# A change to a kernel

A Trainium2 kernel in raw Bass for eight cores. Each change is traced through the code before it is run; then its result is given, and at the end why.

## The inputs

The reference program's inputs, by name, type and shape, before any split over the cores:

~~~text
x: float32 [16, 128, 256]
ctx_2048: float32 [16, 128, 256]
L0_ffn_gate_w: float32 [8, 256]
L0_ffn_gate_b: float32 [8]
L0_ffn_w1: float32 [8, 512, 256]
L0_ffn_b1: float32 [8, 512]
L0_ffn_w2: float32 [8, 256, 256]
L0_ffn_b2: float32 [8, 256]
L1_xattn_Wh: float32 [2, 128, 128]
L1_xattn_wg_w: float32 [256, 256]
L1_xattn_wo_w: float32 [256, 256]
L1_xattn_gn_gamma: float32 [256]
L1_xattn_gn_beta: float32 [256]
L1_ffn_router_w: float32 [2048, 256]
L1_ffn_router_b: float32 [2048]
L1_ffn_expert_w: float32 [8, 256, 256]
L1_ffn_expert_b: float32 [8, 256]
L2_xattn_Wq: float32 [256, 256]
L2_xattn_bq: float32 [256]
L2_xattn_Wkv: float32 [256, 512]
L2_xattn_bkv: float32 [512]
L2_xattn_Wp: float32 [256, 256]
L2_xattn_bp: float32 [256]
L2_ffn_gate_w: float32 [1024, 256]
L2_ffn_gate_b: float32 [1024]
L2_ffn_val_w: float32 [1024, 256]
L2_ffn_val_b: float32 [1024]
L2_ffn_out_w: float32 [256, 1024]
L2_ffn_out_b: float32 [256]
L3_xattn_Wq: float32 [256, 2048]
L3_xattn_Wk: float32 [256, 512]
L3_xattn_Wv: float32 [256, 512]
L3_xattn_Wo: float32 [2048, 256]
L3_xattn_q_norm_w: float32 [128]
L3_xattn_k_norm_w: float32 [128]
L3_ffn_gate_w: float32 [8, 256]
L3_ffn_shared_gate_w: float32 [1, 256]
L3_ffn_shared_gate_up_w: float32 [1408, 256]
L3_ffn_shared_down_w: float32 [256, 704]
L3_ffn_w13: float32 [8, 352, 256]
L3_ffn_w2: float32 [8, 256, 176]
~~~

## The kernel

This version passes the check below. Parts that the changes do not touch are left out, as marked.

~~~python
from contextlib import ExitStack
from concourse import mybir
F32, BF16, F16, U32, F32R = mybir.dt.float32, mybir.dt.bfloat16, mybir.dt.float16, mybir.dt.uint32, mybir.dt.float32r
ALU = mybir.AluOpType
ACT = mybir.ActivationFunctionType
AX = mybir.AxisListType
CORES = 8
P = 128
BATCH, SEQ, D = 16, 128, 256
ROWS = SEQ // CORES
T = BATCH * ROWS // P
TOK = T * P
PER = P // ROWS
KB = D // P
CT = BATCH * SEQ
CTILES = CT // P
BANK = 512
EPS_LN = 1e-5
MAGIC = 1.5 * 2.0 ** 23
class Steps:
    def __init__(self, eng, sem):
        self.eng, self.sem, self.n = eng, sem, 0
    def mark(self, ins):
        self.n += 1
        return ins.then_inc(self.sem, 1)
    def wait(self):
        self.eng.wait_ge(self.sem, self.n)
def after(eng, sem, count):
    if count > 0:
        eng.wait_ge(sem, count)
def carve(arena, start, end):
    at = [start]
    def take(dims, dt=F32, rows=P):
        n = 1
        for d in dims:
            n *= d
        words = n if dt in (F32, U32, F32R) else -(-n // 2)
        v = arena[0:rows, at[0]:at[0] + words]
        at[0] += words
        assert at[0] <= end, (at[0], end)
        if dt not in (F32, F32R):
            v = v.bitcast(dt)
        if len(dims) > 1:
            names = "abcd"[:len(dims)]
            v = v.rearrange(f"p ({' '.join(names)}) -> p {' '.join(names)}", **dict(zip(names, dims)))
        return v
    take.at = at
    return take
def build(nc, d, out):
    ctx = ExitStack()
    with ctx:
        def sem(name):
            return ctx.enter_context(nc.semaphore(name))
        def sb(name, shape, dt=F32):
            return ctx.enter_context(nc.sbuf_tensor(name, shape, dt))
        x_res = sb("x_res", [P, T, D])
        xn = sb("xn", [P, T, D])
        xnT = sb("xnT", [P, KB, TOK])
# ... lines 59 to 61 left out
        ident = sb("ident", [P, P])
# ... lines 63 to 71 left out
        ps = ctx.enter_context(nc.psum_tensor("ps", [P, 8, BANK], F32))
        A_WORDS, B_WORDS, C_WORDS = 13056, 10304, 23700
        A = sb("arena_a", [P, A_WORDS])
# ... lines 75 to 85 left out
        x_done = sem("x_done")
        ln_var, ln_rstd, ln_xn = sem("ln_var"), sem("ln_rstd"), sem("ln_xn")
        ln_tr, ln_ev = sem("ln_transposed"), sem("ln_copied")
        v_own, a_own, g_own = sem("v_own"), sem("a_own"), sem("g_own")
# ... lines 90 to 95 left out
        def load(layers_done, semaphore, *pairs, order=1):
            loads.append((layers_done, order, semaphore, pairs))
            return semaphore, 16 * len(pairs)
        def x_final(eng, k):
            eng.wait_ge(*consts) if k == 0 else eng.wait_ge(x_done, k)
        def rsqrt_gpsimd(gs, to, mean_sq, scale, eps, at=0):
# ... lines 102 to 154 left out
        def l0_attention():
            PAIRS, PT = T * PER // 2, PER // 2
            PLACES = 3
# ... lines 158 to 167 left out
            SC, TR, PV = 0, 4, 7
            TURN, PRODUCT = 2, 3
            def vector(vs):
# ... lines 171 to 182 left out
                for i in range(PAIRS + PRODUCT):
                    if i < PAIRS:
                        eng.wait_ge(sc_made, i + 1)
                        s = SC + 2 * (i % 2)
                        nc.vector.tensor_reduce(nmax[:, i, :], ps[:, s:s + 2, :].rearrange("p b (m n) -> p (b m) n", n=D),
                                                axis=AX.X, op=ALU.max, negate=True).then_inc(mx, 1)
# ... lines 189 to 193 left out
                    if i < PAIRS:
# ... lines 195 to 197 left out
                        for r in range(4):
                            to = prob[:, i % PLACES, r, :]
                            last = nc.vector.tensor_scalar(to, to, rinv[:, i, r:r + 1], None, ALU.mult)
# ... lines 201 to 203 left out
            def gpsimd(gs):
# ... lines 205 to 210 left out
                halves = "p k (g e c) -> p k g e c"
# ... lines 212 to 214 left out
            def scalar(ss):
                eng = ss.eng
                for i in range(PAIRS + TURN):
                    if i < PAIRS:
                        eng.wait_ge(mx, i + 1)
                        after(eng, tr, i - PLACES + 1)
                        for r in range(4):
                            last = nc.scalar.activation(prob[:, i % PLACES, r, :],
                                                        ps[:, SC + 2 * (i % 2) + r // KB, r % KB * D:(r % KB + 1) * D], ACT.Exp,
                                                        bias=nmax[:, i, r:r + 1], accum_out=sums[:, i, r:r + 1])
# ... lines 225 to 231 left out
            def tensor(ts):
# ... lines 233 to 258 left out
                def product(i):
                    t, e, pairs = unit(i)
                    if i == 0:
                        eng.wait_ge(masked, 4)
                    eng.wait_ge(cp_v, i + 1)
                    eng.wait_ge(cp_a, i + 1)
                    for nb in range(KB):
                        for n, rows in enumerate(pairs):
                            m = nc.tensor.matmul(ps[rows, PV, t * D:(t + 1) * D], vt_eo[:, nb, e, t * P + rows.start:t * P + rows.stop], probT[:, n, nb, :],
                                                 start=e == 0 and nb == 0, stop=e == 1 and nb == KB - 1)
                    m.then_inc(pv, 1)
# ... lines 270 to 288 left out
        def experts(name, k, weights, down, take_in, take, small_after, NB, E, act_scale, biased, done, blocks_done, between,
# ... lines 290 to 294 left out
            small = [(gate, d[name + "_gate"]), (sel, d[name + "_sel"])]
            if biased:
                gate_b, ba, bb = take_in([E]), take_in([NB]), take_in([NB])
# ... lines 298 to 304 left out
            lg, top, place = take([T, E]), take([T, 8]), take([T, 8], U32)
# ... lines 306 to 311 left out
            AB, SLOTS, WE, OUT, MISC = 0, 3, 3, 4, LN_BANK
# ... lines 313 to 454 left out
            def scalar(ss):
# ... lines 456 to 472 left out
                for b in range(NB):
# ... lines 474 to 478 left out
                    nc.scalar.activation(sg[:, b % 2, :], ps[:, AB + b % SLOTS, 0:TOK], ACT.Sigmoid, scale=act_scale,
                                         bias=ba_s[:, b:b + 1] if biased else 0.0).then_inc(sig, 1)
# ... lines 481 to 486 left out
            def tensor(ts):
# ... lines 488 to 497 left out
                def products(b):
                    after(eng, ym, block(b - SLOTS + 1))
                    eng.wait_ge(rests, rests_before + w_step(b))
                    eng.wait_ge(vector_parts, vector_before + 1)
                    for n in range(2):
                        for kb in range(KB):
                            m = three(ps[:, AB + b % SLOTS, n * TOK:(n + 1) * TOK], [part[:, b % DEEP, n, kb, :] for part in (w_h, w_l)],
                                      [part[:, kb, :] for part in (x_h, x_l)], kb == 0, kb == KB - 1)
                    m.then_inc(ab, 1)
                def rows(b):
                    after(eng, ym, block(b))
                    nc.tensor.matmul(ps[:, WE, 0:TOK], sel[:, b, :], wT, start=True, stop=True).then_inc(web, 1)
                def down_(b):
# ... lines 511 to 513 left out
                    for j in range(T):
                        to = ps[:, OUT, j * D:(j + 1) * D]
# ... lines 516 to 546 left out
        def l0_ffn():
            NB = 16
# ... lines 549 to 555 left out
        def l3_ffn():
            NB = 17
# ... lines 558 to 566 left out
        def l1_attention():
            H, EPS_GN = 2, 1e-3
# ... lines 569 to 573 left out
            w_in = load(0, sem("a1_weights"), (wh, d["a1_wh"]), (whT, d["a1_whT"]), (wg, d["a1_wg"]), (wo, d["a1_wo"]),
                        (gamma, d["a1_gamma"].broadcast_to([P, D])), (beta, d["a1_beta"].broadcast_to([P, D])), order=2)
            ctx_in = load(2, sem("a1_context"), (ctx_nat, d["ctx"]))
            qT, q2T, cT = take([H, TOK]), take([H, TOK]), take([H, TOK])
# ... lines 578 to 580 left out
            GROUPS = 4
            WIDE = P // GROUPS
            DEEP = BATCH // GROUPS
            attT = take([H, WIDE])
            pick = take([ROWS])
            decay_in = load(2, sem("a1_decay"), (decay, d["a1_decay"]), (pick, d["a1_pick"]), order=0)
# ... lines 587 to 592 left out
            Q, Q2, GB, ST, OB, GT, PR = 0, 1, 2, 3, 0, 3, 1
# ... lines 594 to 598 left out
            cm, cc, cc_v = sem("a1_mixed"), sem("a1_mixed_copied"), sem("a1_mixed_copied_v")
            var_made, rstd_made = sem("a1_var"), sem("a1_rstd")
            gated_made, g_tr, g_cp, pr = sem("a1_gated"), sem("a1_gated_transposed"), sem("a1_gated_copied"), sem("a1_projected")
            def both(bank):
                return ps[:, bank, :].rearrange("p (h t) -> p h t", h=2)
            def vector(vs):
# ... lines 605 to 624 left out
                eng.wait_ge(cm, 2)
# ... lines 626 to 636 left out
                for t in range(T):
                    last = nc.vector.bn_aggr(out=gn_mv[:, t, :], in_=gn_st[:, t, :])
                last.then_inc(var_made, 1)
                eng.wait_ge(rstd_made, 1)
                for t in range(T):
# ... lines 642 to 646 left out
                    nc.vector.tensor_tensor(gated[:, t, :], nrm[:, t, :], shift[:, t, :], ALU.add).then_inc(gated_made, 1)
                for n in range(VCH, KB * VCH):
                    values_largest(vs, n)
                for t in range(T):
                    eng.wait_ge(pr, t + 1)
                    last = nc.vector.tensor_tensor(x_res[:, t, :], x_res[:, t, :], ps[:, PR + t, 0:D], ALU.add)
                last.then_inc(x_done, 1)
# ... lines 654 to 661 left out
            def scalar(ss):
# ... lines 663 to 667 left out
                nc.scalar.activation(qT, both(Q), ACT.Copy).then_inc(copied, 1)
                keys_scalar(ss, 5, True)
                eng.wait_ge(made, Q2_MADE)
                nc.scalar.activation(q2T, both(Q2), ACT.Copy).then_inc(copied, 1)
                keys_scalar(ss, 5, False)
                nc.scalar.activation(gates, both(GB), ACT.Relu).then_inc(copied, 1)
                eng.wait_ge(made, SUMS_MADE)
                nc.scalar.activation(sums_by_group, ps[:, ST, 0:H * P], ACT.Copy).then_inc(copied, 1)
# ... lines 676 to 680 left out
                eng.wait_ge(cm, 1)
                nc.scalar.activation(mixed[:, 0, :, :].rearrange("p k c -> p (k c)"), ps[:, MIXED[0], :], ACT.Copy).then_inc(cc, 1)
                for h in range(H):
                    eng.wait_ge(cm, 3 + h)
                    nc.scalar.activation(cT[:, h, :].rearrange("p (g k s) -> p g k s", g=GROUPS, k=DEEP),
                                         ps[:, TURNED_MIXED[h], :].rearrange("p (k g s) -> p g k s", k=DEEP, g=GROUPS)[:, :, :, 0:ROWS], ACT.Copy
                                         ).then_inc(cc, 1)
# ... lines 688 to 696 left out
            def tensor(ts):
# ... lines 698 to 718 left out
                for h in range(H):
                    for k in range(DEEP):
                        for g in range(GROUPS):
                            b = k * GROUPS + g
                            wide = min(WIDE, TOK - b * ROWS)
# ... lines 724 to 729 left out
                nc.tensor.matmul(ps[0:ROWS, ST, H * P:2 * H * P], pick, sums_by_group, start=True, stop=True).then_inc(sm, 1)
# ... lines 731 to 740 left out
                for h in range(H):
# ... lines 742 to 744 left out
                    m.then_inc(cm, 1)
                turn_staged(6, 1)
                for h in range(H):
                    eng.wait_ge((cc, cc_v)[h], 1)
                    for k in range(DEEP):
                        m = nc.tensor.transpose(ps[:, TURNED_MIXED[h], k * P:(k + 1) * P], mixed[:, h, k, :], ident[:])
                    m.then_inc(cm, 1)
                eng.wait_ge(cc, 1 + H)
                for t in range(T):
                    for h in range(H):
                        m = nc.tensor.matmul(ps[:, OB, t * D + h * P:t * D + (h + 1) * P], cT[:, h, t * P:(t + 1) * P], wh[:, h, :],
                                             start=True, stop=True)
                m.then_inc(om, 1)
                for t in range(T):
                    eng.wait_ge(gated_made, t + 1)
                    for kb in range(KB):
                        m = nc.tensor.transpose(ps[:, GT + t, kb * P:(kb + 1) * P], gated[:, t, kb * P:(kb + 1) * P], ident[:])
                    m.then_inc(g_tr, 1)
                    if t == 0:
                        turn_staged(7, 0)
                for t in range(T):
                    eng.wait_ge(g_cp, t + 1)
                    for kb in range(KB):
                        m = nc.tensor.matmul(ps[:, PR + t, 0:D], gatedT[:, kb, t * P:(t + 1) * P], wo[:, kb, :],
                                             start=kb == 0, stop=kb == KB - 1)
                    if t == 0:
                        m.then_inc(pr, 1)
                m.then_inc(pr, 1)
                turn_staged(7, 1)
            return tensor, scalar, vector, gpsimd
        def l1_ffn():
# ... lines 776 to 817 stand in the diff
                    nc.vector.tensor_tensor(mid2, h[:, :, 0, :], h[:, :, 1, :], ALU.min)
# ... lines 819 to 938 stand in the diff
        TINY = 1e-8
        K2 = carve(C, 0, KEEP2)
        a2_kT = K2([HPAIRS, CT], BF16)
        a2_vi = K2([CTILES, D], F16)
        a2_qT = K2([H2, TOK], BF16)
        a2_wq, a2_wkv, a2_wp = K2([KB, D]), K2([KB, 2 * D]), K2([KB, D])
        a2_bq, a2_bk, a2_bp = K2([D]), K2([D]), K2([D])
        a2_vT = C[:, 8192:8192 + KB * CT].rearrange("p (k t) -> p k t", k=KB)
        S2 = carve(C, STAGE, SCR)
        a2_a, a2_b = S2([T * H2, E2]), S2([2, T * H2, E2])
        SLOT = 64
        a2_stage = [S2([T * HPAIRS, 2, SLOT], BF16) for _ in range(2)]
        a2_parts = [s[:, :, :, 0:3 * E2].rearrange("p n q (i e) -> p n q i e", i=3) for s in a2_stage]
        a2_step, a2_rec = S2([T * H2]), S2([T * H2])
        a2_bv = S2([KB])
        a2_vmax, a2_vstep, a2_vrec = S2([KB]), S2([KB]), S2([KB])
        a2_vmaxes = S2([KB, CT // BANK])
        a2_in = load(0, sem("a2_weights"), (a2_wq, d["a2_wq"]), (a2_wkv, d["a2_wkv"]), (a2_wp, d["a2_wp"]),
                     (a2_bq, d["a2_bq"].broadcast_to([P, D])), (a2_bk, d["a2_bk"].broadcast_to([P, D])),
                     (a2_bp, d["a2_bp"].broadcast_to([P, D])), (a2_bv, d["a2_bv"]), order=0.5)
# ... lines 959 to 964 left out
        vm, vc, vq, vt_tn, vt_cp, wp_ok = (sem("a2_" + s) for s in ("values", "values_copied", "values_quantised", "values_turned",
# ... lines 966 to 972 left out
        def quantise(vs, u, bias_row, scale):
# ... lines 974 to 976 left out
            nc.vector.tensor_tensor(a2_a.rearrange("p (j h) e -> p j (h e)", j=T), ps[:, PROJ, :].rearrange("p (j c) -> p j c", c=D),
                                    bias_row.unsqueeze(1).broadcast_to([P, T, D]), ALU.add).then_inc(kread, 1)
# ... lines 979 to 998 left out
        def keys_scalar(ss, u, first):
            eng = ss.eng
            if first:
# ... lines 1002 to 1005 left out
                nc.scalar.activation(staged(u, 0), a2_b_pairs(u), ACT.Copy).then_inc(kp0, 1)
            else:
                eng.wait_ge(kr1, u + 1)
                nc.scalar.activation(staged(u, 1), a2_b_pairs(u), ACT.Copy).then_inc(kp1, 1)
# ... lines 1010 to 1017 left out
        def keys_gpsimd(gs, u, first):
            eng = gs.eng
            if first:
                eng.wait_ge(kp0, u + 1)
                nc.gpsimd.tensor_tensor(a2_b_pairs(u), a2_b_pairs(u), staged(u, 0), ALU.subtract).then_inc(kr1, 1)
            else:
                eng.wait_ge(kp1, u + 1)
                nc.gpsimd.tensor_tensor(staged(u, 2), a2_b_pairs(u), staged(u, 1), ALU.subtract).then_inc(kp2, 1)
# ... lines 1026 to 1097 left out
        VQ_WORDS = KB * CT // 2
# ... lines 1099 to 1104 left out
        def values_vector(vs):
            eng = vs.eng
            vs.mark(nc.vector.tensor_reduce(a2_vmax, a2_vmaxes, axis=AX.X, op=ALU.max))
            vs.wait()
            vs.mark(nc.vector.tensor_scalar(a2_vstep, a2_vmax, 1.0 / 127.0, TINY, ALU.mult, ALU.max))
            vs.wait()
            vs.mark(nc.vector.reciprocal(a2_vrec, a2_vstep))
            vs.wait()
            for kb in range(KB):
                vs.mark(nc.vector.tensor_scalar(a2_vT[:, kb, :], a2_vT[:, kb, :], a2_vrec[:, kb:kb + 1], MAGIC, ALU.mult, ALU.add))
                last = nc.vector.tensor_scalar(a2_wp[:, kb, :], a2_wp[:, kb, :], a2_vstep[:, kb:kb + 1], None, ALU.mult)
            last.then_inc(wp_ok, 1)
            vs.wait()
            nc.vector.tensor_scalar(a2_vq, a2_vT, MAGIC, None, ALU.subtract).then_inc(vq, 1)
        VFILL = 4
        def values_turn(n):
            nc.tensor.wait_ge(vq, 1)
            if n == 0:
                nc.tensor.wait_ge(kcp, CTILES)
                nc.tensor.wait_ge(kread, UNITS)
            after(nc.tensor, vt_cp, n - 1)
            for k in range(VFILL):
                for kb in range(KB):
                    c = n * VFILL + k
                    m = nc.tensor.transpose(banked(PROJ + n % 2, F16)[:, (k * KB + kb) * P:(k * KB + kb + 1) * P],
                                            a2_vq[:, kb, c * P:(c + 1) * P], ident_hf[:])
            m.then_inc(vt_tn, 1)
        def values_turned_scalar(ss, n):
            ss.eng.wait_ge(vt_tn, n + 1)
            nc.scalar.activation(a2_vi[:, n * VFILL:(n + 1) * VFILL, :].rearrange("p c e -> p (c e)"), banked(PROJ + n % 2, F16), ACT.Copy
                                 ).then_inc(vt_cp, 1)
        def l2_attention():
            LEVELS = 255.0
            N, HALVES, HALF, PLACES = H2 * T, 2, CT // 2, 3
# ... lines 1139 to 1144 left out
            bias, less_first, first = take([2, HALVES]), take([T, H2]), take([T, H2])
# ... lines 1146 to 1154 left out
            sm, bm, em, fm = sem("a2_scores"), sem("a2_bias"), sem("a2_exp"), sem("a2_first_factor")
# ... lines 1156 to 1160 left out
            QU = UNITS
# ... lines 1162 to 1164 left out
            def part(n, half, buffer):
# ... lines 1166 to 1187 left out
            def q_rows(q, j):
                rows = slice(q * SLOT, q * SLOT + 3 * E2)
                return (a2_qT.rearrange("p (n q) t -> p n q t", q=2)[rows, :, q, j * P:(j + 1) * P],
                        banked(TURNED, BF16).rearrange("p (n t) -> p n t", n=HPAIRS)[rows, :, :])
            def vector(vs):
# ... lines 1193 to 1204 left out
                for j in range(T):
                    eng.wait_ge(ktn, CTILES + j + 1)
                    to, src = q_rows(1, j)
                    nc.vector.tensor_copy(to, src).then_inc(qcp, 1)
                for i in range(N + 4):
# ... lines 1210 to 1214 left out
                    if i < N:
                        h, j = divmod(i, T)
                        for half, start in enumerate((START, bias[:, i % 2, 0:1])):
                            eng.wait_ge(sm, HALVES * i + half + 1)
                            after(eng, bm, HALVES * i + half)
                            nc.vector.tensor_scalar(scaled, score(i, half), nsq[:, j, h:h + 1], start, ALU.mult, ALU.min,
                                                    accum_out=bias[:, i % 2, half:half + 1]).then_inc(bm, 1)
# ... lines 1222 to 1245 left out
            def scalar(ss):
# ... lines 1247 to 1250 left out
                for q in range(2):
                    last = nc.scalar.activation(a2_parts[QU % 2][:, :, q, :, :],
# ... lines 1253 to 1255 left out
                for j in range(T):
                    eng.wait_ge(ktn, CTILES + j + 1)
                    to, src = q_rows(0, j)
                    nc.scalar.activation(to, src, ACT.Copy).then_inc(kcp, 1)
                def exps(n, half):
# ... lines 1261 to 1267 left out
                    nc.scalar.activation(part(n, half, ex), score(n, half), ACT.Exp, scale=sq[:, j, h:h + 1], bias=bias[:, n % 2, half:half + 1],
                                         accum_out=sums[:, j, h, half:half + 1]).then_inc(em, 1)
# ... lines 1270 to 1282 left out
            def tensor(ts):
# ... lines 1284 to 1313 left out
                def product(n):
                    h, j = divmod(n, T)
                    if j == 0:
                        after(eng, om, h)
                    for copies in ta:
                        eng.wait_ge(copies, n + 1)
                    c0 = j * E2
                    for c in range(CTILES):
                        v = a2_vi[:, c, h * E2:(h + 1) * E2]
                        nc.tensor.matmul(ps[:, PVB, c0:c0 + E2], nT[:, n % 2, c, :], v, start=c == 0, stop=False)
                        m = nc.tensor.matmul(ps[:, PVB, c0:c0 + E2], less, v, start=False, stop=c == CTILES - 1)
                    m.then_inc(pv, 1)
# ... lines 1326 to 1371 left out
        def l2_ffn():
# ... lines 1373 to 1385 left out
            GB, VB, HT, OUT, MISC = 3, 5, LN_BANK, 3, LN_BANK
# ... lines 1387 to 1389 left out
            def vector(vs):
# ... lines 1391 to 1401 left out
                for t in range(T):
                    last = nc.vector.tensor_scalar(x_int[:, t, :], xn[:, t, :], x_rec[:, t:t + 1], MAGIC, ALU.mult, ALU.add)
# ... lines 1404 to 1576 left out
        def weights3_rest(eng):
# ... lines 1578 to 1580 left out
            for kb in range(KB):
                last = nc.gpsimd.tensor_tensor(wv_l[kb], a3_wv[:, kb, :], wv_h[:, kb, :], ALU.subtract)
# ... lines 1583 to 1669 left out
        def l3_attention():
            H, G = H3, G3
            R = H // G
            COLS = R * ROWS
            GROUPS = BATCH // 2
# ... lines 1675 to 1677 left out
            nmax, bias, sums, rinv = (take([GROUPS, G]) for _ in range(4))
            PROBS = 3
# ... lines 1680 to 1684 left out
            sm, bm, em, pn = sem("a3_scores"), sem("a3_bias"), sem("a3_exp"), sem("a3_normed")
            tn, pc, om, oc, rm = sem("a3_turned"), sem("a3_turned_copied"), sem("a3_products"), sem("a3_products_copied"), sem("a3_result")
            QB, SS, SC, TR, PV, OUT = 3, LN_BANK, 0, 2, 4, 6
# ... lines 1688 to 1691 left out
            def vector(vs):
# ... lines 1693 to 1706 left out
                for i in range(GROUPS + 2):
# ... lines 1708 to 1715 left out
                    if i < GROUPS:
# ... lines 1717 to 1721 left out
                        nc.vector.tensor_tensor(bias[:, i, :], nmax[:, i, :], q_rs[:, :, i], ALU.mult).then_inc(bm, 1)
# ... lines 1723 to 1726 left out
                eng.wait_ge(rm, T)
                nc.vector.tensor_tensor(x_res[:], x_res[:], ps[:, OUT, :].rearrange("p (t c) -> p t c", t=T), ALU.add).then_inc(x_done, 1)
# ... lines 1729 to 1737 left out
            def scalar(ss):
# ... lines 1739 to 1743 left out
                for n in range(QP):
# ... lines 1745 to 1747 left out
                    nc.scalar.activation(qT[:, :, 2 * n:2 * n + 2, :].rearrange("p b h s -> p h b s"),
                                         ps[:, QB + n % 4, :].rearrange("p (h b s) -> p h b s", h=2, b=BATCH), ACT.Copy).then_inc(qc, 1)
                for n in range(2):
                    values3_scalar(ss, CTILES - LATE + n, LATE_BANKS[n])
                for i in range(GROUPS + 3):
                    if i == 1:
                        values3_scalar(ss, CTILES - 1, LATE_BANKS[0])
                    if i < GROUPS:
                        eng.wait_ge(bm, i + 1)
                        after(eng, tn, i - PROBS + 1)
                        for g in range(G):
                            last = nc.scalar.activation(probs[i % PROBS][:, g, :], ps[:, SC + i % 2, g * P:(g + 1) * P], ACT.Exp,
                                                        scale=q_rs[:, g, i:i + 1], bias=bias[:, i, g:g + 1], accum_out=sums[:, i, g:g + 1])
                        last.then_inc(em, 1)
                    n = i - 3
                    if n >= 0:
                        eng.wait_ge(om, n + 1)
                        nc.scalar.activation(oT[:, :, 2 * n:2 * n + 2, :].rearrange("p h b s -> p b h s"),
                                             ps[:, PV + n % 2, :].rearrange("p (b h s) -> p b h s", b=2, h=H), ACT.Copy).then_inc(oc, 1)
            def tensor(ts):
# ... lines 1768 to 1798 left out
                eng.wait_ge(k3_cp, CTILES)
# ... lines 1800 to 1813 left out
                def product(i):
                    eng.wait_ge(pc, i + 1)
                    after(eng, oc, i - 1)
                    if i == 0:
                        eng.wait_ge(v3_cp, CTILES)
                    for b in range(2):
                        for g in range(G):
                            at = b * H * ROWS + g * COLS
                            m = nc.tensor.matmul(ps[:, PV + i % 2, at:at + COLS], val[:, 2 * i + b, g * P:(g + 1) * P],
                                                 probT[:, i % 2, g * P + b * COLS:g * P + (b + 1) * COLS], start=True, stop=True)
                    m.then_inc(om, 1)
                def result(t):
# ... lines 1826 to 1829 left out
                    m.then_inc(rm, 1)
# ... lines 1831 to 1869 left out
        def _(sp):
            done = 0
            for layers_done, _, semaphore, pairs in sorted(loads, key=lambda l: l[:2]):
                if layers_done > done:
                    done = int(layers_done)
                    sp.wait_ge(x_done, done)
                if layers_done == 4.5:
                    sp.wait_ge(ktn, CTILES + T)
                if layers_done == 6.5:
                    sp.wait_ge(A3_QUERIES, 8)
                    sp.wait_ge(v3_cp, CTILES)
                for to, source in pairs:
                    sp.dma_start(to, source).then_inc(semaphore, 16)
            sp.wait_ge(x_done, len(parts))
            sp.dma_start(out, x_res[:]).then_inc(out_done, 16)
            sp.wait_ge(out_done, 16)
def kernel(**inputs):
# ... lines 1887 to 1891 left out
    def blocks(a):
        return a.reshape(a.shape[0] // P, P, a.shape[1]).transpose(1, 0, 2)
# ... lines 1894 to 1907 left out
    expert_of = np.concatenate([np.full(shared, 8), np.repeat(np.arange(8), inter)])
    expert_of = np.concatenate([expert_of, np.full(rows3 - len(expert_of), -1)])
    gate3 = padded(np.concatenate([ffn[:shared], w13[:, :inter].reshape(-1, D)]), rows3)
    up3 = padded(np.concatenate([ffn[shared:], w13[:, inter:].reshape(-1, D)]), rows3)
    down3 = padded(np.concatenate([f["L3_ffn_shared_down_w"].T, f["L3_ffn_w2"].transpose(0, 2, 1).reshape(-1, D)]), rows3)
    context = f["ctx_2048"]
    every = {
        "ctx": context.transpose(1, 0, 2),
        "ctxT": blocks(context.reshape(-1, D).T),
        "iota8": np.broadcast_to(np.arange(8, dtype=np.float32), (P, 8)),
        "even_odd": even_odd,
        "m0_gate": blocks(f["L0_ffn_gate_w"].T), "m0_gate_b": f["L0_ffn_gate_b"][None, :],
        "m0_wa": blocks(f["L0_ffn_w1"][:, 0::2].reshape(-1, D).T), "m0_wb": blocks(f["L0_ffn_w1"][:, 1::2].reshape(-1, D).T),
        "m0_ba": f["L0_ffn_b1"][:, 0::2].reshape(-1, P).T, "m0_bb": f["L0_ffn_b1"][:, 1::2].reshape(-1, P).T,
        "m0_w2": blocks(f["L0_ffn_w2"].transpose(0, 2, 1).reshape(-1, D)), "m0_b2": f["L0_ffn_b2"],
        "m0_sel": selector(8, np.repeat(np.arange(8), D)),
        "a1_wh": f["L1_xattn_Wh"].transpose(1, 0, 2), "a1_whT": f["L1_xattn_Wh"].transpose(2, 0, 1),
        "a1_wg": blocks(f["L1_xattn_wg_w"]), "a1_wo": blocks(f["L1_xattn_wo_w"]),
# ... lines 1926 to 1932 stand in the diff
        "a2_bp": f["L2_xattn_bp"][None, :],
        "f2_gate": blocks(f["L2_ffn_gate_w"].T), "f2_val": blocks(f["L2_ffn_val_w"].T), "f2_out": blocks(f["L2_ffn_out_w"].T),
        "f2_gate_b": f["L2_ffn_gate_b"][None, :], "f2_val_b": f["L2_ffn_val_b"][None, :], "f2_out_b": f["L2_ffn_out_b"][None, :],
        "a3_wq": blocks(f["L3_xattn_Wq"]), "a3_wk": blocks(f["L3_xattn_Wk"]), "a3_wv": blocks(f["L3_xattn_Wv"]),
        "a3_wo": blocks(f["L3_xattn_Wo"]), "a3_qw": f["L3_xattn_q_norm_w"][:, None], "a3_kw": f["L3_xattn_k_norm_w"][:, None],
        "m3_gate": blocks(np.concatenate([f["L3_ffn_gate_w"], f["L3_ffn_shared_gate_w"]]).T),
        "m3_wa": blocks(gate3.T), "m3_wb": blocks(up3.T), "m3_w2": blocks(down3), "m3_sel": selector(9, expert_of),
    }
    every = {f"in_{k}": np.ascontiguousarray(v) for k, v in every.items()}
    def tiles(a, c):
        return a[:, c * ROWS:(c + 1) * ROWS].reshape(T, P, D).transpose(1, 0, 2)
    maps = []
    for c in range(CORES):
        mine = {
            "x": tiles(f["x"], c), "a0_ctx": tiles(context, c),
            "a0_ctxT": blocks(context[:, c * ROWS:(c + 1) * ROWS].reshape(TOK, D).T),
            "a1_decay": decay[:, c * ROWS:(c + 1) * ROWS, :].transpose(1, 0, 2),
        }
        maps.append({**every, **{f"in_{k}": np.ascontiguousarray(v) for k, v in mine.items()}})
# ... lines 1952 to 1957 left out
    return np.concatenate(cores, axis=1)
~~~

## The check

Each version is built for the chip and then run in the instruction-level simulator with its race detector on. The run must end, and the outputs must be finite and agree with the reference within bounds. A version can fail by a data race, a semaphore race, a deadlock, NaN or inf, wrong values, a read of memory that it has not written, or a refusal by the build. The simulator fills memory that was never written with NaN and refuses most reads of bytes that still belong to an earlier tile.

## Change 1, to the kernel above

~~~diff
--- before.py
+++ after.py
@@ -776,42 +776,40 @@
             E, O = 8, D
             W = carve(B, 2080, B_WORDS)
             router, expert = W([KB, E * O]), W([KB, E * O])
-            take = carve(A, 0, A_WORDS)
-            router_b, expert_b = take([E, O]), take([O], rows=E)
-            lg = take([T, E, O])
+            take = carve(A, 0, A_WORDS - VQ_WORDS)
+            router_b, pick, expert_b = take([KB, E]), take([E, E]), take([O], rows=E)
+            lg = take([KB, E, TOK])
+            hi1, lo1 = take([4, TOK]), take([4, TOK])
+            odds = take([E, TOK])
+            products_1 = take([E, O])
             small = carve(C, SCR, C_WORDS)
-            hi1, lo1 = take([4, O]), take([4, O])
-            hi2, lo2, mid2 = small([2, O]), small([2, O]), small([2, O])
-            m1, lo3, m2, gap = small([T, O]), small([O]), small([T, O]), small([T, O])
-            p1, p2 = small([T, O]), small([T, O])
-            junk = take([2, E, O], BF16)
-            c_second, c_top, c = small([T, E]), small([T, E]), small([T, E])
-            cT = small([P], rows=E)
+            hi2, lo2, mid2 = small([2, TOK]), small([2, TOK]), small([2, TOK])
+            m1, lo3, m2, both = small([TOK]), small([TOK]), small([TOK]), small([TOK])
+            diagonal = small([E, P])
+            c, cT, part = small([T, E]), small([TOK], rows=E), small([O])
             w_in = load(2, sem("m1_weights"), (router, d["m1_router"]), (expert, d["m1_expert"]))
-            b_in = load(2, sem("m1_biases"), (router_b, d["m1_router_b"].rearrange("a (e o) -> a e o", e=E).broadcast_to([P, E, O])),
+            b_in = load(2, sem("m1_biases"), (router_b, d["m1_router_b"]), (pick, d["m1_pick"]),
                         (expert_b, d["m1_expert_b"].rearrange("a (e o) -> (a e) o", e=E)))
-            LG, EX, BI = 0, 0, 4
-            lm, lb, ba = sem("m1_logits"), sem("m1_logits_biased"), sem("m1_biases_added")
-            tm, pm, dm, cm = sem("m1_two_largest"), sem("m1_weights_of_two"), sem("m1_less_second"), sem("m1_mix")
-            ct, cc, bm, em, xa = sem("m1_mix_transposed"), sem("m1_mix_copied"), sem("m1_mixed_biases"), sem("m1_products"), sem("m1_added")
+            CB, BIAS, TURNED_C, OB = 4, 5, 6, 7
+            lm, lb = sem("m1_logits"), sem("m1_logits_biased")
+            om_, sm_, wm = sem("m1_odds"), sem("m1_sigmoids"), sem("m1_weights_made")
+            cm, cc, ct, cs = sem("m1_mix"), sem("m1_mix_copied"), sem("m1_mix_turned"), sem("m1_mix_by_token")
+            em, ec, dg = sem("m1_products"), sem("m1_products_copied"), sem("m1_diagonal")
+            rm = sem("m1_result")
             PAIRS = E // 2
             HALF = E // 2
+            ORDER = (0, 1, 4, 5, 2, 3, 6, 7)
+            def logit(ob, e):
+                return ps[:, ob * PAIRS + e // 2, e % 2 * TOK:(e % 2 + 1) * TOK]
             def vector(vs):
                 eng = vs.eng
                 ln_vector(vs, 3)
-                eng.wait_ge(*b_in)
-                def two_largest(t):
-                    for n in range(PAIRS + 1):
-                        if n < PAIRS:
-                            pair = slice(2 * n, 2 * n + 2)
-                            eng.wait_ge(lm, t * PAIRS + n + 1)
-                            nc.vector.tensor_tensor(lg[:, t, pair, :], ps[:, LG + n, :].rearrange("p (e o) -> p e o", e=2),
-                                                    router_b[:, pair, :], ALU.add).then_inc(lb, 1)
-                        if n:
-                            eng.wait_ge(lb, t * PAIRS + n)
-                            a, b = (lg[:, t, 2 * n - 2 + e, :] for e in range(2))
-                            nc.vector.tensor_tensor(hi1[:, n - 1, :], a, b, ALU.max)
-                            vs.mark(nc.vector.tensor_tensor(lo1[:, n - 1, :], a, b, ALU.min))
+                def two_largest(ob):
+                    for i in range(2):
+                        eng.wait_ge(lb, ob * E + (i + 1) * HALF)
+                        a, b = (lg[:, ob, e:e + 2, :] for e in (2 * i, HALF + 2 * i))
+                        nc.vector.tensor_tensor(hi1[:, 2 * i:2 * i + 2, :], a, b, ALU.max)
+                        vs.mark(nc.vector.tensor_tensor(lo1[:, 2 * i:2 * i + 2, :], a, b, ALU.min))
                     vs.wait()
                     h, w = (x.rearrange("p (a b) o -> p a b o", b=2) for x in (hi1, lo1))
                     nc.vector.tensor_tensor(hi2, h[:, :, 0, :], h[:, :, 1, :], ALU.max)
@@ -819,120 +817,137 @@
                     vs.mark(nc.vector.tensor_tensor(lo2, w[:, :, 0, :], w[:, :, 1, :], ALU.max))
                     vs.wait()
                     vs.mark(nc.vector.tensor_tensor(lo2, mid2, lo2, ALU.max))
-                    nc.vector.tensor_tensor(m1[:, t, :], hi2[:, 0, :], hi2[:, 1, :], ALU.max)
+                    nc.vector.tensor_tensor(m1, hi2[:, 0, :], hi2[:, 1, :], ALU.max)
                     nc.vector.tensor_tensor(lo3, hi2[:, 0, :], hi2[:, 1, :], ALU.min)
                     vs.wait()
-                    vs.mark(nc.vector.tensor_tensor(m2[:, t, :], lo2[:, 0, :], lo2[:, 1, :], ALU.max))
-                    vs.wait()
-                    nc.vector.tensor_tensor(m2[:, t, :], m2[:, t, :], lo3, ALU.max).then_inc(tm, 1)
-                    eng.wait_ge(tm, 2 * t + 1)
-                    nc.vector.tensor_tensor(gap[:, t, :], m1[:, t, :], m2[:, t, :], ALU.subtract).then_inc(tm, 1)
-                def mix(t):
-                    eng.wait_ge(pm, t + 1)
-                    for e in range(E):
-                        if e % HALF == 0:
-                            eng.wait_ge(dm, 2 * t + e // HALF + 1)
-                        nc.vector.scalar_tensor_tensor(junk[:, 0, e, :], lg[:, t, e, :], 0.0, p2[:, t, :], op0=ALU.is_equal, op1=ALU.mult,
-                                                       accum_out=c_second[:, t, e:e + 1])
-                        last = nc.vector.scalar_tensor_tensor(junk[:, 1, e, :], lg[:, t, e, :], 0.0, p1[:, t, :], op0=ALU.is_gt, op1=ALU.mult,
-                                                              accum_out=c_top[:, t, e:e + 1])
-                    vs.mark(last)
-                    vs.wait()
-                    nc.vector.tensor_tensor(c[:, t, :], c_second[:, t, :], c_top[:, t, :], ALU.add).then_inc(cm, 1)
-                    eng.wait_ge(cm, t + 1)
-                def add(t):
-                    eng.wait_ge(bm, t + 1)
-                    nc.vector.tensor_tensor(x_res[:, t, :], x_res[:, t, :], ps[:, BI, D:2 * D], ALU.add).then_inc(ba, 1)
-                    eng.wait_ge(ba, t + 1)
-                    if t == 0:
-                        eng.wait_ge(xa, PAIRS)
-                        vs.mark(nc.vector.tensor_reduce(m1[:, 0, :], lg[:, 0, :, :].rearrange("p e o -> p o e"), axis=AX.X, op=ALU.add))
+                    vs.mark(nc.vector.tensor_tensor(m2, lo2[:, 0, :], lo2[:, 1, :], ALU.max))
+                    vs.wait()
+                    vs.mark(nc.vector.tensor_tensor(m2, m2, lo3, ALU.max))
+                    vs.wait()
+                    vs.mark(nc.vector.tensor_tensor(both, m1, m2, ALU.add))
+                    vs.wait()
+                def wide(x):
+                    return x.unsqueeze(1).broadcast_to([P, HALF, TOK])
+                def weights(ob):
+                    halves = [slice(n * HALF, (n + 1) * HALF) for n in range(2)]
+                    for n in halves:
+                        nc.vector.scalar_tensor_tensor(odds[:, n, :], lg[:, ob, n, :], 2.0, wide(both), op0=ALU.mult, op1=ALU.subtract).then_inc(om_, 1)
+                    eng.wait_ge(om_, 2 * ob + 2)
+                    for n in halves:
+                        vs.mark(nc.vector.tensor_tensor(lg[:, ob, n, :], lg[:, ob, n, :], wide(m2), ALU.is_ge))
+                    vs.wait()
+                    for i, n in enumerate(halves):
+                        eng.wait_ge(sm_, 2 * ob + i + 1)
+                        nc.vector.tensor_tensor(lg[:, ob, n, :], lg[:, ob, n, :], odds[:, n, :], ALU.mult).then_inc(wm, 1)
+                values_vector(vs)
+                eng.wait_ge(*b_in)
+                two_largest(0)
+                weights(0)
+                eng.wait_ge(wm, 2)
+                two_largest(1)
+                weights(1)
+                eng.wait_ge(ct, 1)
+                nc.vector.tensor_copy(c, ps[:, TURNED_C, 0:T * E].rearrange("p (t e) -> p t e", t=T)).then_inc(cs, 1)
+                eng.wait_ge(cs, 1)
+                eng.wait_ge(em, 2 * PAIRS)
+                def product(e):
+                    return ps[:, e // 2, e % 2 * O:(e % 2 + 1) * O]
+                vs.mark(nc.vector.tensor_scalar(part, product(0), c[:, 0, 0:1], None, ALU.mult))
+                eng.wait_ge(ct, 2)
+                vs.mark(nc.vector.tensor_tensor(x_res[:, 0, :], x_res[:, 0, :], ps[:, BIAS, 0:O], ALU.add))
+                vs.wait()
+                for e in range(1, E):
+                    to = part if e % 2 == 0 else x_res[:, 0, :]
+                    vs.mark(nc.vector.scalar_tensor_tensor(to, product(e), c[:, 0, e:e + 1], to, op0=ALU.mult, op1=ALU.add))
+                    if e % 2 == 0 or e == E - 1:
                         vs.wait()
-                        vs.mark(nc.vector.tensor_tensor(x_res[:, 0, :], x_res[:, 0, :], m1[:, 0, :], ALU.add))
-                        return
-                    for n in range(PAIRS):
-                        vs.wait()
-                        eng.wait_ge(em, t * PAIRS + n + 1)
-                        for e in range(2):
-                            i = nc.vector.scalar_tensor_tensor(x_res[:, t, :], ps[:, EX + n % PAIRS, e * O:(e + 1) * O],
-                                                               c[:, t, 2 * n + e:2 * n + e + 1], x_res[:, t, :], op0=ALU.mult, op1=ALU.add)
-                            if e == 0:
-                                vs.mark(i)
-                                vs.wait()
-                        i.then_inc(xa, 1)
-                        eng.wait_ge(xa, t * PAIRS + n + 1)
-                values_vector(vs)
-                two_largest(0)
-                two_largest(1)
-                mix(0)
-                mix(1)
-                add(0)
-                add(1)
+                vs.mark(nc.vector.tensor_tensor(x_res[:, 0, :], x_res[:, 0, :], part, ALU.add))
+                eng.wait_ge(rm, 1)
+                nc.vector.tensor_tensor(x_res[:, 1, :], x_res[:, 1, :], ps[:, OB, 0:O], ALU.add)
+                vs.wait()
                 eng.sem_inc(x_done, 1)
             def gpsimd(gs):
-                eng = gs.eng
                 ln_gpsimd(gs, 3)
-                eng.wait_ge(*b_in)
-                for t in range(T):
-                    eng.wait_ge(tm, 2 * t + 1)
-                    for half in range(2):
-                        l = lg[:, t, half * HALF:(half + 1) * HALF, :]
-                        nc.gpsimd.tensor_tensor(l, l, m2[:, t, :].unsqueeze(1).broadcast_to([P, HALF, O]), ALU.subtract).then_inc(dm, 1)
             def scalar(ss):
                 eng = ss.eng
                 ln_scalar(eng, 3)
-                for t in range(T):
-                    if t:
-                        for n in range(CTILES // VFILL):
-                            values_turned_scalar(ss, n)
-                    eng.wait_ge(tm, 2 * t + 2)
-                    nc.scalar.activation(p1[:, t, :], gap[:, t, :], ACT.Sigmoid)
-                    nc.scalar.activation(p2[:, t, :], gap[:, t, :], ACT.Sigmoid, scale=-1.0).then_inc(pm, 1)
-                for t in range(T):
-                    eng.wait_ge(ct, t + 1)
-                    after(eng, bm, t)
-                    nc.scalar.activation(cT, ps[0:E, BI, 0:P], ACT.Copy).then_inc(cc, 1)
-                    if t == 0:
-                        for n in range(PAIRS):
-                            eng.wait_ge(em, n + 1)
-                            for e in range(2):
-                                last = nc.scalar.activation(lg[:, 0, 2 * n + e, :], ps[:, EX + n, e * O:(e + 1) * O], ACT.Copy,
-                                                            scale=c[:, 0, 2 * n + e:2 * n + e + 1])
-                            last.then_inc(xa, 1)
+                eng.wait_ge(*b_in)
+                for ob in range(KB):
+                    for n, e in enumerate(ORDER):
+                        if n % 2 == 0:
+                            eng.wait_ge(lm, ob * PAIRS + n // 2 + 1)
+                        nc.scalar.activation(lg[:, ob, e, :], logit(ob, e), ACT.Identity, bias=router_b[:, ob, e:e + 1]).then_inc(lb, 1)
+                def sigmoids(ob):
+                    for n in range(2):
+                        eng.wait_ge(om_, 2 * ob + n + 1)
+                        half = odds[:, n * HALF:(n + 1) * HALF, :].rearrange("p e t -> p (e t)")
+                        nc.scalar.activation(half, half, ACT.Sigmoid).then_inc(sm_, 1)
+                def products_copied(n):
+                    eng.wait_ge(em, n + 1)
+                    nc.scalar.activation(products_1[:, 2 * n:2 * n + 2, :].rearrange("p e o -> p (e o)"), ps[:, n, :], ACT.Copy).then_inc(ec, 1)
+                sigmoids(0)
+                for n in range(PAIRS):
+                    products_copied(n)
+                for n in range(CTILES // VFILL):
+                    values_turned_scalar(ss, n)
+                sigmoids(1)
+                eng.wait_ge(cm, 1)
+                nc.scalar.activation(cT, ps[0:E, CB, 0:TOK], ACT.Copy).then_inc(cc, 1)
+                eng.wait_ge(cs, 1)
+                for e in range(E):
+                    last = nc.scalar.activation(diagonal[:, e, :], ident[:], ACT.Copy, scale=c[:, 1, e:e + 1])
+                    if e % HALF == HALF - 1:
+                        last.then_inc(dg, 1)
             def tensor(ts):
                 eng = ts.eng
                 eng.wait_ge(vc, KB * VCH)
                 ln_tensor(eng, 3)
                 eng.wait_ge(*w_in)
-                eng.wait_ge(*b_in)
                 xnT_ready(eng, 3)
-                def products(n):
-                    t, pair = divmod(n, PAIRS)
-                    after(eng, lb, T * PAIRS - PAIRS + n % PAIRS + 1)
-                    after(eng, xa, n - PAIRS + 1)
+                for ob in range(KB):
+                    for n, e in enumerate(ORDER):
+                        for kb in range(KB):
+                            m = nc.tensor.matmul(logit(ob, e), router[:, kb, e * O + ob * P:e * O + (ob + 1) * P], xnT[:, kb, :],
+                                                 start=kb == 0, stop=kb == KB - 1)
+                        if n % 2:
+                            m.then_inc(lm, 1)
+                def products(t, n):
+                    if t:
+                        eng.wait_ge(lb, E)
+                    else:
+                        eng.wait_ge(ec, n + 1)
                     for kb in range(KB):
-                        m = nc.tensor.matmul(ps[:, EX + n % PAIRS, :], xnT[:, kb, t * P:(t + 1) * P], expert[:, kb, pair * BANK:(pair + 1) * BANK],
+                        m = nc.tensor.matmul(ps[:, n, :], xnT[:, kb, t * P:(t + 1) * P], expert[:, kb, n * BANK:(n + 1) * BANK],
                                              start=kb == 0, stop=kb == KB - 1)
                     m.then_inc(em, 1)
+                for n in range(PAIRS):
+                    products(1, n)
+                eng.wait_ge(lb, KB * E)
+                values_turn(0)
+                values_turn(1)
+                for n in range(PAIRS):
+                    products(0, n)
+                for n in range(2, CTILES // VFILL):
+                    values_turn(n)
+                for ob in range(KB):
+                    for e in range(E):
+                        eng.wait_ge(wm, 2 * ob + e // HALF + 1)
+                        m = nc.tensor.matmul(ps[0:E, CB, 0:TOK], pick[:, e, :], lg[:, ob, e, :], start=ob == 0 and e == 0,
+                                             stop=ob == KB - 1 and e == E - 1)
+                m.then_inc(cm, 1)
+                eng.wait_ge(cc, 1)
+                eng.wait_ge(vt_cp, CTILES // VFILL)
                 for t in range(T):
-                    for n in range(PAIRS):
-                        after(eng, lb, (t - 1) * PAIRS + n + 1)
-                        for kb in range(KB):
-                            m = nc.tensor.matmul(ps[:, LG + n, :], xnT[:, kb, t * P:(t + 1) * P], router[:, kb, n * BANK:(n + 1) * BANK],
-                                                 start=kb == 0, stop=kb == KB - 1)
-                        m.then_inc(lm, 1)
-                for n in range(PAIRS):
-                    products(n)
-                for n in range(CTILES // VFILL):
-                    values_turn(n)
+                    m = nc.tensor.transpose(ps[:, TURNED_C, t * E:(t + 1) * E], cT[:, t * P:(t + 1) * P], ident[0:E, 0:E])
+                m.then_inc(ct, 1)
                 for t in range(T):
-                    eng.wait_ge(cm, t + 1)
-                    after(eng, ba, t)
-                    nc.tensor.transpose(ps[0:E, BI, 0:P], c[:, t, :], ident[:]).then_inc(ct, 1)
-                    eng.wait_ge(cc, t + 1)
-                    nc.tensor.matmul(ps[:, BI, D:2 * D], cT, expert_b, start=True, stop=True).then_inc(bm, 1)
-                    for n in (PAIRS,) if t == 0 else range(PAIRS + 1, T * PAIRS):
-                        products(n)
+                    m = nc.tensor.matmul(ps[:, (BIAS, OB)[t], 0:O], cT[:, t * P:(t + 1) * P], expert_b, start=True, stop=t == 0)
+                    if t == 0:
+                        m.then_inc(ct, 1)
+                for e in range(E):
+                    eng.wait_ge(dg, e // HALF + 1)
+                    m = nc.tensor.matmul(ps[:, OB, 0:O], diagonal[:, e, :], products_1[:, e, :], start=False, stop=e == E - 1)
+                m.then_inc(rm, 1)
             return tensor, scalar, vector, gpsimd
         H2, E2 = 16, 16
         HPAIRS = H2 // 2
@@ -1926,7 +1941,8 @@
         "a1_pick": np.concatenate([np.eye(P // 4, ROWS, dtype=np.float32)] * 4),
         "a1_gamma": f["L1_xattn_gn_gamma"][None, :], "a1_beta": f["L1_xattn_gn_beta"][None, :],
         "m1_router": blocks(f["L1_ffn_router_w"].reshape(D, 8, D).transpose(2, 1, 0).reshape(D, -1)),
-        "m1_router_b": f["L1_ffn_router_b"].reshape(D, 8).T.reshape(1, -1),
+        "m1_router_b": blocks(f["L1_ffn_router_b"].reshape(D, 8)),
+        "m1_pick": np.broadcast_to(np.eye(8, dtype=np.float32).reshape(1, 8, 8), (P, 8, 8)),
         "m1_expert": blocks(f["L1_ffn_expert_w"].reshape(-1, D).T), "m1_expert_b": f["L1_ffn_expert_b"].reshape(1, -1),
         "a2_wq": blocks(f["L2_xattn_Wq"]), "a2_wkv": blocks(f["L2_xattn_Wkv"]), "a2_wp": blocks(f["L2_xattn_Wp"]),
         "a2_bq": f["L2_xattn_bq"][None, :], "a2_bk": f["L2_xattn_bkv"][None, :D], "a2_bv": f["L2_xattn_bkv"][D:].reshape(KB, P).T,
~~~

### Trace

1. Hunks, in order.
 - Carving: `take` ends at `A_WORDS - VQ_WORDS`. `lg` becomes [2,8,256], feature on partitions. New: `odds`, `products_1`, `diagonal`, `part`, `both`, `pick`.
 - Loads: `b_in` brings `router_b`, `pick` and `expert_b`.
 - Banks: `logit` covers 0..7; `CB, BIAS, TURNED_C, OB` are 4, 5, 6, 7. New semaphores `om_`, `sm_`, `wm`, `cs`, `ec`, `dg`, `rm`.
 - Vector: new `two_largest`, `weights`, and a rewritten tail on `x_res` and `x_done`.
 - GpSimd: the subtraction block goes.
 - Scalar: logit copies with bias, sigmoids, product copies, diagonals.
 - Tensor: transposed logits, products for t=1 then t=0, mix, turn, bias, diagonal products.
 - Host: `m1_router_b` reshaped, `m1_pick` added.

2. Space. T=2, TOK=256, VQ_WORDS=2*2048/2=2048, so A's limit is 11008 words. The sum is 16+64+256+4096+1024+1024+2048+2048=10576, so 432 words remain (1728 bytes). The small carve needs 3*512+4*256+1024+16+256+256=4112 words. The old one needed 1536+512+256+512+512+1024+48+128=4528. Both fit. The biases land in words 0..335, inside the old load's 0..2303.

3. Layout. Router columns are `e*O+ob*P`, and the host builds columns as e*D+o, so the output is [feature, token]. The bias host array is `blocks` of [256,8], giving [128,2,8], which matches `router_b[:, ob, e:e+1]`. `m1_pick` is [128,8,8]; `pick[:, e, :]` is one in column e, so output row e is the sum over features. The shapes agree.

4. Are logits read too early? `ORDER` is 0,1,4,5,2,3,6,7, and `lm` rises after each pair. For ob=0, i=0 the vector waits for `lb`≥4, when experts 0,1,4,5 are stored, and it reads 0:2 and 4:6. For i=1 it waits for 8 and reads 2:4 and 6:8. For ob=1 the thresholds are 12 and 16. This closes. Two groups share a bank, but each closes before the next `start`, and both finish before scalar sees `lm`.

5. Arithmetic. `odds` = 2l-(m1+m2), which is m1-m2 for the largest and m2-m1 for the second. The sigmoid gives the old `p1` and `p2`, and `is_ge` m2 selects the two. `om_`≥2 (then 4) precedes the in-place mask; `sm_` precedes each multiply. `odds` is rewritten for ob=1 only after `wm`≥2. Closed by `eng.wait_ge(wm, 2)`.

6. Do the second-block logits overwrite live key data in banks 5 and 6? The kcp copies and `PROJ`'s value stand in left-out lines. `wait_ge(vc, KB * VCH)`, `ln_tensor` and `xnT_ready` precede the writes, and the layer norm sits behind the previous part in the scalar and vector queues, which are strict FIFO by the Trainium skill's TensorE page. The printed lines show no violation, but do not fully prove this either.

7. Bank reuse later. Products t=1 overwrite banks 0..3 after `lb`≥8, when all ob=0 logits are copied. `values_turn(0)` follows `lb`≥16. Products t=0 for n wait for `ec`≥n+1, so each bank is copied first. CB is bank 4, drained by `lb`=16. Banks 6 and 5 are written after `vt_cp` reaches its full count. OB is bank 7, drained by `lb`=16. While vector reads TURNED_C, tensor writes 5 and 7, which are different banks.

8. Can the queues deadlock? Scalar: 16 logits, sigmoids(0), four product copies (em 1..4), value copies, sigmoids(1), cm. Tensor: products(1), two value turns, products(0), remaining turns, then wm 1..4. Turn 2 needs `vt_cp`≥1, which follows the product copies, whose tensor work is already issued. Vector's weights(0) needs sigmoids(0) only; weights(1) needs sigmoids(1), after the value copies. Then cm, cc, ct=1, cs, dg=1,2, rm follow. No cycle appears.

9. Mixed products. `cT` is [8,256]; the transposes fill columns 0..15 of bank 6 for `c`. `OB` starts with the bias group (`start=True`, `stop=False` for t=1), then eight diagonal products with `start=False` add. No other `start` falls in bank 7 between them. `products_1` is complete because tensor already waited for `ec`≥4. `diagonal` is guarded by `dg`.

10. Vector tail, tile 0. `part` and `x_res[:, 0, :]` are marked and waited. e=1 writes x_res marked; e=2 writes part and waits, which covers both; e=3 then reads x_res safely; e=4 and e=6 wait again; e=7 waits before the final add. That add is marked. Tile 0 closes.

11. Vector tail, tile 1. The lines are:
 `eng.wait_ge(rm, 1)`
 `nc.vector.tensor_tensor(x_res[:, 1, :], x_res[:, 1, :], ps[:, OB, 0:O], ALU.add)`
 `vs.wait()`
 `eng.sem_inc(x_done, 1)`
 Does the wait cover this add? `Steps.wait` waits for `self.n`, raised only by `mark`. The add has neither `vs.mark` nor `then_inc`, so `n` still names the tile 0 add. The wait can pass while the tile 1 add is in flight. The increment is not attached to the add either. "Engine vs sequencer instructions" on the Trainium skill's PSUM page says a sequencer-only increment can fire while earlier engine work is still in flight.
 In the old tail, `i.then_inc(xa, 1)` and the wait for that same count came before `sem_inc`; that pair is gone.

12. Who reads those bytes? The next part works on `x_res` behind `x_final`, which waits for `x_done`. Its layer norm lines are left out, but it must normalise tile 1 as well, and the l2 attention result is later added to it. A reader on vector itself is not saved: the Trainium skill's VectorE page says the DRAIN does not make a same-engine read after a write safe. Nothing else increments for this add before `x_done`. The write of `x_res[:, 1, :]` and its next reader are therefore unordered. Whether the add's read of bank 7 is confirmed when the next layer norm transposes may use a bank rests on left-out lines.

13. Weighing. Space, shapes, counts and the queue cycle close. The early use of banks 5 and 6, which would also be a race, rests on left-out lines. The unmarked tile 1 add is unordered on every schedule, since no wait names it, and the race detector should meet it at the first layer norm read in l2 attention. Values would most likely be right apart from that, so the forecast is a data race.

Verdict before the run: it fails with a data race (chance of passing: 6 in 100).

### Result

The version failed with a data race.

~~~text
RaceCondition: Single-core race (core 0)
READ(x_res) without proper synchronization with prior op WRITE(x_res) which is DVE instruction #299, but this READ is only synchronized with DVE instructions through #298.
Prior Instruction I-5730 : DVE TensorTensor wait:S[m1_result]>=1 out=[dt.float32@x_res_set+256:[[512, 128], [1, 256]]] in=[dt.float32@x_res_set+256:[[512, 128], [1, 256]], dt.float32@ps_set+3584:[[4096, 128], [1, 256]]] op=AluOpType.add 
Current Instruction I-5736 : DVE BNStats out=[dt.float32@bn_st_set+6:[[12, 128], [1, 6]]] in=[dt.float32@x_res_set+256:[[512, 128], [1, 256]]]  update:S[v_own]++1
~~~

## Trying a fix

Step 11 found this fault: DVE #299, the add into `x_res[:, 1, :]` behind `m1_result`>=1, is unmarked, so `vs.wait()` covers only #298, the tile 0 add. The BNStats of I-5736 at `x_res_set+256` then reads tile 1 unordered. A repair can count that add.

~~~diff
--- before.py
+++ after.py
@@ -864,5 +864,5 @@
                 vs.mark(nc.vector.tensor_tensor(x_res[:, 0, :], x_res[:, 0, :], part, ALU.add))
                 eng.wait_ge(rm, 1)
-                nc.vector.tensor_tensor(x_res[:, 1, :], x_res[:, 1, :], ps[:, OB, 0:O], ALU.add)
+                vs.mark(nc.vector.tensor_tensor(x_res[:, 1, :], x_res[:, 1, :], ps[:, OB, 0:O], ALU.add))
                 vs.wait()
                 eng.sem_inc(x_done, 1)
~~~

With `vs.mark` the add raises `v_own` and the following `vs.wait()` names that count, so `sem_inc` on `x_done` and the BNStats come after both tiles are written. The count stays consistent, since `Steps` keeps it. The remaining risk is a second fault that the first one hid, in the later use of the banks or the arena by l2 attention, which rests partly on left-out lines. Chance of passing: 84 in 100.

The patched version passed the check.

The run confirms that the tile 1 add was the write missing from the waited count, and shows no second fault in the simulator; the patched version was not run on a chip. The patch cures the fault: the existing wait now covers the add before `x_done` is published. It gives up no part of the change. Another cure is an increment and wait of the add's own, as `xa` gave. The forecast's `v_own` rests on a left-out binding, which the message makes likely.

## Why change 1 failed

The kernel's own `Steps` class decides the case: `wait` covers what `mark` has counted, and by that wait an instruction issued without an increment is covered only through a later counted one on its queue. None stood between the tile 1 add and the wait. Before the change, `i.then_inc(xa, 1)` and a wait for that same count stood ahead of `eng.sem_inc(x_done, 1)`, so the separate increment was safe there.

Chip: the VectorE page denies that DRAIN protects a same-engine read after a write, but reports that one intervening DVE op removed the stale reads. A tile 0 BNStats likely stands between, so harm here is open; not run.

The trace in hindsight. Step 11 decided the case, and step 12 rightly expected a layer norm reader on the vector engine. The space sums of step 2 recount to the same totals.

Step 6 rested on left-out lines about banks 5 and 6, and so did step 12's doubt about bank 7. The patched version keeps the accesses to banks 5 and 6, so in the simulator those are settled; a chip run is not shown. The bank 7 read is different: the patch puts its completion ahead of `x_done`, so the pass clears the repaired order and does not show that the failing version's read was ordered. Step 12 did not weigh an instruction standing between write and read, which leaves real harm less certain than the race itself.

To carry over. When a rewritten tail ends in a counted wait followed by a standalone semaphore increment, check that the last write, or a compute instruction or an explicit drain after it on the same engine's queue, raises the count waited for, or that the last write carries the published increment.
